# A change to a kernel

A Trainium2 kernel in raw Bass. Each change is traced through the code before it is run; then its result is given, and at the end why.

## The inputs

From the reference program:

~~~python
kernel_name = 'mk_gps_d2_gnn_r8_9a125d'
~~~

The reference program's inputs, by name, type and shape:

~~~text
x: float32 [384, 1024]
src: int32 [6144]
dst: int32 [6144]
edge_type_5: int32 [6144]
L0_gnn_edge_type_weights: float32 [4]
L0_gnn_wq: float32 [1024, 1024]
L0_gnn_bq: float32 [1024]
L0_gnn_wk: float32 [1024, 1024]
L0_gnn_bk: float32 [1024]
L0_gnn_wv: float32 [1024, 1024]
L0_gnn_bv: float32 [1024]
L0_gnn_wiq: float32 [1024, 1024]
L0_gnn_biq: float32 [1024]
L0_gnn_wik: float32 [1024, 1024]
L0_gnn_bik: float32 [1024]
L0_gnn_wiv: float32 [1024, 1024]
L0_gnn_biv: float32 [1024]
L0_gnn_wo: float32 [1024, 1024]
L0_gnn_bo: float32 [1024]
L0_mix_Wq: float32 [1024, 512]
L0_mix_Wk: float32 [1024, 512]
L0_mix_Wv: float32 [1024, 512]
L0_mix_Wo: float32 [512, 1024]
L0_mix_bo: float32 [1024]
L0_ffn_w1: float32 [512, 1024]
L0_ffn_b1: float32 [512]
L0_ffn_w2: float32 [1024, 512]
L0_ffn_b2: float32 [1024]
L1_gnn_W1: float32 [1024, 512]
L1_gnn_b1: float32 [512]
L1_gnn_Wg: float32 [4, 1024, 1]
L1_gnn_bg: float32 [4, 1]
L1_mix_Wq: float32 [1024, 1024]
L1_mix_bq: float32 [1024]
L1_mix_Wk: float32 [1024, 1024]
L1_mix_bk: float32 [1024]
L1_mix_Wv: float32 [1024, 1024]
L1_mix_bv: float32 [1024]
L1_mix_Wp: float32 [1024, 1024]
L1_mix_bp: float32 [1024]
L1_ffn_gate_W: float32 [1024, 8]
L1_ffn_W1: float32 [8, 1024, 256]
L1_ffn_b1: float32 [8, 256]
L1_ffn_W2: float32 [8, 256, 1024]
L1_ffn_b2: float32 [8, 1024]
~~~

## The kernel

This version passes the check below. Parts that the changes do not touch are left out, as marked.

~~~python
import concourse.bass as bass
from concourse import mybir
import math
from contextlib import ExitStack
F32 = mybir.dt.float32
F32R = mybir.dt.float32r
BF16 = mybir.dt.bfloat16
F16 = mybir.dt.float16
I32 = mybir.dt.int32
U32 = mybir.dt.uint32
ALU = mybir.AluOpType
ACT = mybir.ActivationFunctionType
X = mybir.AxisListType.X
P = 128
N = 384
NT = N // P
D = 1024
KD = D // P
H0, DH = 16, 64
HID = 512
KH = HID // P
E = 6144
EC = E // P
NTYPE = 4
HOPS = 4
EXPERTS, EHID = 8, 256
HALF = 512
EPS = 1e-5
CLIP = 1e-5
ROUND = 12582912.0
NO_EDGE = -1.0e30
LATER = 4096.0
GROUPS = EC // 4
LATE, BEHIND = 5, 9
RAW, RING, AHEAD = 3, 4, 3
TILED = RING
ROWS = {}
_at = 0
for _n, _l in (("biv", D), ("bo", D), ("mix_bo", D), ("ffn_b1", HID), ("ffn_b2", D), ("gnn_b1", HID),
               ("wg0", D), ("bk", D), ("wg1", D), ("bv", D), ("wg2", D), ("bq", D), ("wg3", D), ("bp", D)):
    ROWS[_n] = (_at, _l)
    _at += _l
ROW_ORDER = list(ROWS)
ROW_SLOTS = 3
def whole(*names):
    return {n: (slot, ((n, 0, ROWS[n][1]),)) for n, slot in names}
LOADS = {**whole(("biv", 0), ("ffn_b1", 1), ("gnn_b1", 2), ("wg0", 0)),
         "bqk0": (1, (("bq", 0, HALF), ("bk", 0, HALF))), **whole(("wg1", 2), ("bv", 0), ("wg2", 1)),
         "bqk1": (2, (("bq", HALF, D), ("bk", HALF, D))), **whole(("wg3", 1))}
COLS = {"v1": 0, "q1": 8, "k1": 16, "q2": 24, "k2": 32, "e1": 40}
def schedule():
    steps, units = [], []
    def unit(name, i):
        steps.append(("unit", len(units), name, i))
        units.append((name, i))
    def run(name, a, b):
        for i in range(a, b):
            unit(name, i)
    steps.append(("transpose", "xn1"))
    first = [("v1", i) for i in range(KD)] + [("mk", i) for i in range(4)] + [("v2", i) for i in range(8)] + [("mv", i) for i in range(4)]
    for n, u in enumerate(first):
        unit(*u)
# ... lines 63 to 73 left out
    steps.append(("mix0_qT", (0, 1)))
    run("q1", 6, 7)
    steps.append(("mix0_qT", (2, 3)))
    run("q1", 7, 8)
    steps.append(("mix0_out", (0, 1)))
    run("k1", 0, 1)
    steps.append(("mix0_out", (2, 3)))
    run("k1", 1, 4)
    steps.append(("ffn_abs", 0))
    run("k1", 4, 5)
    steps.append(("ffn_mean", 0))
    run("k1", 5, 7)
    steps.append(("degree",))
    steps.append(("w_cast", 0))
    run("k1", 7, 8)
    steps.append(("norm",))
    unit("k2", 0)
    unit("q2", 0)
    steps.append(("first_k", "q2", 1))
    steps.append(("scores", 0))
    steps.append(("scores", 1))
    steps.append(("exps", 0))
    steps.append(("normalise", 0))
    unit("k2", 1)
    steps.extend([("probs", 0), ("exps", 1), ("normalise", 1)])
    unit("q2", 1)
    steps.append(("attend", 0))
    unit("q2", 2)
    steps.append(("scores", 2))
    for h in range(1, H0):
        steps.append(("probs", h))
        if h + 1 < H0:
            steps.append(("exps", h + 1))
            steps.append(("normalise", h + 1))
        odd = h % 2 == 1 and h // 2 + 2 < KD
# ... lines 109 to 126 left out
    def tiled(name, c, t, a=0, b=TILED):
        return ("tile", name, c, t, a, b)
# ... lines 129 to 138 left out
                  ("h_factor", 2), ("square", 2), ("xn3_T", 0), ("x_out", 1), ("h_round", 2), ("h_T", 2),
                  ("h_ev", 2), ("xn3_hi", 0), ("ffn_o", 2)])
    run("g1", 0, 4)
    steps.extend([("xn3_lo", 0), tiled("g1", 0, 0, 0, 2), ("x_norm", 1),
                  ("ahead_lo",), ("ahead_lo",), ("x_out", 2), ("xn3_T", 1), tiled("g1", 0, 0, 2, 4), ("xn3_hi", 1),
                  ("xn3_lo", 1), tiled("g1", 0, 1, 0, 2), ("x_norm", 2), ("xn3_T", 2), tiled("g1", 0, 1, 2, 4),
                  ("xn3_hi", 2), ("xn3_lo", 2), ("g1_out", 0), tiled("g1", 0, 2, 0, 2), tiled("g1", 0, 2, 2, 4),
                  ("g1_out", 1), ("ahead",), ("ahead",), ("g1_out", 2)])
    def exps(name, c, *tiles):
        return [("soft_exp", name, c, t) for t in tiles]
    def ends(name, c, *tiles):
        return [("soft_end", name, c, t) for t in tiles]
    after = {1: [("hop_dot", 0)], 3: [("hop_row", 0), ("hop_mul", 0)], 4: [("hop_msg", 0), *exps("q", 0, 0)],
             5: [*exps("q", 0, 1), *ends("q", 0, 0)], 6: [("hop_sum", 0), *exps("q", 0, 2), *ends("q", 0, 1), ("hop_dot", 1)],
             7: ends("q", 0, 2), 8: [("hop_row", 1), *exps("k", 0, 0), ("hop_mul", 1)],
             9: [("hop_msg", 1), *exps("k", 0, 1), *ends("k", 0, 0)],
             10: [("queries", 0), *exps("k", 0, 2), *ends("k", 0, 1)],
             11: [("hop_sum", 1), ("queries", 1), *ends("k", 0, 2)], 12: [("hop_dot", 2)],
             14: [("context", 0), ("hop_row", 2), ("hop_mul", 2)], 15: [("hop_msg", 2), ("y", 0, 0)],
             16: [("y", 0, 2), *exps("q", 1, 0), ("hop_sum", 2)],
             17: [*exps("q", 1, 1), *ends("q", 1, 0), ("transpose_y", 0), ("hop_dot", 3)],
             18: [*exps("q", 1, 2), *ends("q", 1, 1)],
             19: [("transpose_y", 1), *ends("q", 1, 2), ("hop_row", 3), ("hop_mul", 3)], 20: [("hop_msg", 3), *exps("k", 1, 0)],
             21: [("queries", 2), *exps("k", 1, 1), *ends("k", 1, 0)], 22: [*exps("k", 1, 2), *ends("k", 1, 1), ("hop_sum", 3)],
             23: [("queries", 3), *ends("k", 1, 2)]}
    n = 0
    for c in range(2):
        for name in ("q", "k", "v"):
            for i in range(4 * c, 4 * c + 4):
                unit(name, i)
                n += 1
                steps.extend(after.get(n, []))
    run("wp", 0, 1)
    steps.extend([("part", 0, 1, "wp", 4), ("context", 1)])
# ... lines 173 to 205 left out
def evacuation_order(steps):
    steps = list(steps)
    for n in range(len(steps) - 1):
        if steps[n][0] == "scores" and steps[n][1] > 1 and steps[n + 1][0] == "unit":
            steps[n], steps[n + 1] = steps[n + 1], steps[n]
    n = steps.index(("scores", 2))
    steps[n - 1], steps[n] = steps[n], steps[n - 1]
    return steps
STEPS, UNITS = schedule()
EVAC_STEPS = evacuation_order(STEPS)
UNIT_OF = {u: n for n, u in enumerate(UNITS)}
FEATURE_MAJOR = {"v1": "xn1", "mk": "xn1", "q1": "xn1", "k1": "xn1", "q2": "q1", "k2": "k1", "e1": "xn4"}
NODE_MAJOR = {"v2": ("v1", 4), "mv": ("xn1", 4), "mq": ("xn1", 4), "wo": ("o", 6), "g1": ("xn3", 4), "k": ("xn3", 4),
              "v": ("xn3", 4), "q": ("xn3", 4), "wp": ("y", 4), "e2": ("h", 8)}
STAGGERED = (("wp", 1), ("e2", 1))
BY_TILE = (("wo", 1), ("g1", 0))
def by_tile(name, i):
    per = NODE_MAJOR[name][1] if name in NODE_MAJOR else 1
    return (name, i // per) in BY_TILE and i % per >= per - TILED
def held(name, i):
    return by_tile(name, i) and (name, i) != ("wo", 12 - TILED)
IN_PARTS = {("wp", 4): 1, ("wp", 1): 2, ("wp", 5): 2}
def plan_banks():
    uses, fulls, where = [0] * 8, [0] * 8, {}
    def product(name, bank, unit=None):
        uses[bank] += 1
        if unit is None:
            fulls[bank] += 1
            where[name] = (bank, uses[bank], None, fulls[bank])
        else:
            where[name] = (bank, uses[bank], "unit", unit + 1)
    single = group = 0
    for s in STEPS:
        kind = s[0]
        if kind == "unit":
            _, u, name, i = s
            if name in FEATURE_MAJOR:
                if name in ("v1", "mk"):
                    product(f"{name}.{i}", i % 3, u)
                elif name in ("q2", "k2"):
                    product(f"{name}.{i}", {("k2", 0): 1, ("k2", 1): 1, ("q2", 0): 4, ("q2", 2): 1}.get((name, i), 0), u)
                else:
                    product(f"{name}.{i}", i % 6 if name == "e1" else single % 6, u)
                    single += 1
            else:
                per = NODE_MAJOR[name][1]
                if i % per == 0:
                    for t in range(NT):
                        b = {("wo", 0): (0, 6, 1), ("e2", 0): (4, 5, 0), ("e2", 8): (1, 2, 3)}.get((name, i), tuple(range(
                            3 * (group % 2), 3 * (group % 2) + 3)))[t]
                        product(f"{name}.{i // per}.{t}", b, UNIT_OF[(name, i + per - 1)] if t == NT - 1 else None)
                    group += 1
        elif kind == "edges":
            q = s[1] + s[2]
            if q < GROUPS and (s[2] or q == 0):
                product(f"keys.{q}", 7 - q % 2)
        elif kind == "transpose":
            for k in range(KD):
                product(f"{s[1]}.{k}", (0, 6, 1, 2, 3, 4, 5, 7)[k] if s[1] == "xn1" else k)
        elif kind == "transpose_y":
            for k in range(2 * s[1], 2 * s[1] + 2):
                product(f"y.{k}", 6 + k % 2)
        elif kind == "degree":
            product("degree", 7)
        elif kind == "norm":
            product("norm", 7)
        elif kind == "mix0_kT":
            for t in s[1]:
# ... lines 274 to 301 left out
        elif kind == "xn3_T":
            for b in range(2):
                product(f"xn3.{s[1]}.{b}", 6 + b)
        elif kind == "hop_row":
            product(f"ai.{s[1]}", 3 * (group % 2) + 2)
        elif kind == "hop_sum":
# ... lines 308 to 327 left out
WHERE = plan_banks()
SOFTMAXES = (("mq", 0), ("q", 0), ("k", 0), ("q", 1), ("k", 1))
def sub_no(name, c, t):
    return NT * SOFTMAXES.index((name, c)) + t + 1
def gps_kernel(nc, weights, x_in, edges, rows, cols, tiny, w1_in, w2_in, gate_in, eb2_in, out):
    with ExitStack() as ctx:
        def sem(name):
            return ctx.enter_context(nc.semaphore(name))
        base = (nc.sbuf_base + 63) // 64 * 64
        fence = ctx.enter_context(nc.sbuf_tensor("fence", [P, (nc.sbuf_usable_end - nc.sbuf_base) // 4 - 16], F32))
        del fence
        def at(name, shape, dt, kib):
            return nc.alloc_sbuf_tensor_at(name, shape, dt, offset=base + int(kib * 1024))
# ... lines 341 to 347 left out
        mask = at("mask", [P, NT, N], F32, MASK)
        count = at("count", [P, NT, N], F32, CNT)
        def pair(name, chunks, width, kib):
            return at(name, [P, 2, chunks, width], F32R, kib)
        TT = {"xn1": pair("xn1T", KD, N, R0), "v1": pair("v1T", KD, N, R1), "q1": pair("q1T", KD, N, R1),
# ... lines 353 to 355 left out
        xn1 = at("xn1_nat", [P, NT, D], F32, R2 + 10)
        edge_i = at("edge_i", [P, 3, EC], I32, R2)
        edge_f = at("edge_f", [P, 3, EC], F32, R2 + 1)
        key = at("key", [P, EC], F32, R3)
        four0 = at("four0", [P, EC], F32, R2 + 2.25)
        cls = at("cls", [P, EC], F32, R2 + 2.5)
        flat = at("flat", [P, EC], F32, R3 + 0.25)
        spare = at("spare", [P, EC], F32, R3 + 0.5)
        beyond = at("beyond", [P, 4], F32, R3 + 0.75)
        beyond_i = at("beyond_i", [P, 4], I32, R3 + 0.78125)
        same = at("same", [P, 2, 4 * P], F32, R3 + 2)
        later = at("later", [P, 7 * P], F32, R3 + 6)
        chosen = at("chosen", [P, EC], F32, R2 + 8)
        key_part = at("key_part", [P, 2, EC], F16, R3 + 1)
        v2f = at("v2f", [P, NT, D], F32, AT + 18)
        v2 = at("v2", [P, 2, NT, D], F32R, R2)
# ... lines 372 to 460 left out
        total = at("total", [P, EC], F32, SMALL + 4.25)
        def table(name):
            return nc.dram_tensor(name, (N * N + 4 * P, 1), F32, kind="Internal").ap()
        def tiles_of(tab):
            return tab[0:N * N].rearrange("(t p m) o -> p t (m o)", p=P, m=N)
        mask_table, count_table = table("mask_table"), table("count_table")
        bank = [ctx.enter_context(nc.psum_tensor(f"bank{b}", [P, 512], F32)) for b in range(8)]
# ... lines 468 to 485 left out
        scattered, summed = sem("scattered"), sem("summed")
        ln_stats, ln_rstd, nat_ready = sem("ln_stats"), sem("ln_rstd"), sem("nat_ready")
        xn1_ready, xn4_ready = sem("xn1_ready"), sem("xn4_ready")
        counted, dis_ready = sem("counted"), sem("dis_ready")
# ... lines 490 to 507 left out
        aij_ready, msg_f, msg_ready = sem("aij_ready"), sem("msg_f"), sem("msg_ready")
# ... lines 509 to 519 left out
        def f(ap):
            return ap.bitcast(F32)
        def out_of(name):
            return bank[WHERE[name][0]]
        def wait_bank(pe, name):
            b, n, _, _ = WHERE[name]
            if n > 1:
                pe.wait_ge(bank_emptied[b], n - 1)
        def wait_full(eng, name):
            b, _, by, n = WHERE[name]
            eng.wait_ge(unit_done if by else bank_full[b], n)
        def full(ins, name):
            ins.then_inc(bank_full[WHERE[name][0]], 1)
        def wait_emptied(eng, name):
            b, n, _, _ = WHERE[name]
            eng.wait_ge(bank_emptied[b], n)
        def emptied(ins, name):
            ins.then_inc(bank_emptied[WHERE[name][0]], 1)
        def wait_unit(eng, name, i):
            eng.wait_ge(unit_done, UNIT_OF[(name, i)] + 1)
        def wait_split(eng, u):
            eng.wait_ge(unit_split, u + 1)
        def row_slot(name):
            slot, landed = LOADS[name][0], 0
            for n, (at_, parts) in LOADS.items():
                landed += 16 * len(parts) * (at_ == slot)
                if n == name:
                    return slot, landed
        def wait_row(eng, name):
            slot, n = row_slot(name)
            eng.wait_ge(row_landed[slot], n)
        def row(name, a=0, b=None):
            return row_sb[:, row_slot(name)[0], a:sum(q - p for _, p, q in LOADS[name][1]) if b is None else b]
        def bcast(ap, shape):
            return ap.unsqueeze(len(shape) - 1).to_broadcast(shape)
        def soft_tile(name, c, t):
            if name == "mq":
                return mqn[:, t]
            return qf[:, t, c * HALF:(c + 1) * HALF] if name == "q" else kf[:, t]
        def heads(ap):
            return ap.rearrange("p (h d) -> p h d", d=DH)
# ... lines 561 to 565 left out
            def load_row(name, free=None):
                if free:
                    free()
                slot, at_ = LOADS[name][0], 0
                for n, a, b in LOADS[name][1]:
                    o = ROWS[n][0]
                    sp.dma_start(row_sb[:, slot, at_:at_ + b - a],
                                 rows[o + a:o + b].partition_broadcast(P)).then_inc(row_landed[slot], 16)
                    at_ += b - a
# ... lines 575 to 625 left out
        def _(pool):
            pn = [0]
            def link(ins):
                pn[0] += 1
                ins.then_inc(p_chain, 1)
                pool.wait_ge(p_chain, pn[0])
# ... lines 632 to 640 left out
            def power(dst, src, scale, n):
                link(pool.tensor_scalar(dst, src, scale, EPS, ALU.mult, ALU.add))
                return pool.tensor_tensor(dst, dst, minus_half[:, 0:n], ALU.pow)
            def norm_power():
                for t in range(NT):
                    pool.wait_ge(ln_stats, NT * lns[0] + t + 1)
                    ins = pool.tensor_tensor(rstd[:, t:t + 1], var[:, t:t + 1], minus_half[:, 0:1], ALU.pow)
                    if lns[0] in (0, 2) and t < NT - 1:
                        link(ins)
                        ins = pool.tensor_scalar(shift[:, 1, t:t + 1], mv[:, t, 0:1], rstd[:, t:t + 1], -1.0, ALU.mult, ALU.mult)
                    ins.then_inc(ln_rstd, 1)
                lns[0] += 1
            def add_row(name, t, dst):
                o, n = ROWS[name]
                return pool.dma_start(dst[:, t], rows[o:o + n].partition_broadcast(P), accum_op=ALU.add)
            def scatter(tab, n, src, **how):
                return pool.indirect_dma_start(tab[:, :], bass.IndirectOffsetOnAxis(ap=place[:, n:n + 1].bitcast(U32), axis=0),
                                               src, None, **how)
            lns = [0]
            norm_power()
            link(pool.memset(mask[:], 8 * NO_EDGE))
            pool.dma_start(tiles_of(mask_table), mask[:]).then_inc(mask_clear, 16)
            link(pool.memset(later[:], LATER))
            pool.affine_select(out=later[:], in_=later[:], compare_op=ALU.is_gt, fill=1.0, base=-3 * P,
                               pattern=[[1, 7 * P]], channel_multiplier=-1).then_inc(consts, 1)
            link(pool.iota(beyond_i[:], pattern=[[P, 4]], base=N * N, channel_multiplier=1))
            pool.tensor_copy(beyond[:], beyond_i[:]).then_inc(consts, 1)
            for t in range(NT):
                ins = pool.iota(place[:, EC + t:EC + t + 1], pattern=[[1, 1]], base=t * P * (N + 1), channel_multiplier=N + 1)
                if t:
                    ins.then_inc(consts, 1)
            link(pool.memset(count[:], 0.0))
            pool.dma_start(tiles_of(count_table), count[:]).then_inc(count_clear, 16)
            for s in STEPS:
                if s == ("edges", 0, 0):
                    pool.wait_ge(consts, 7)
                    pool.wait_ge(count_clear, 16)
                    for q in range(GROUPS):
                        pool.wait_ge(placed, q + 1)
                        if q:
                            pool.wait_ge(summed, 16 * 4 * q)
                        for c in range(4 * q, 4 * q + 4):
                            scatter(count_table, c, total[:, c:c + 1], compute_op=ALU.add).then_inc(summed, 16)
                        if q == 0:
                            pool.wait_ge(mask_clear, 16)
                            pool.wait_ge(w8_ready, 1)
                            for t in range(NT):
                                scatter(mask_table, EC + t, w8[:, 2, NTYPE - 1:NTYPE]).then_inc(scattered, 16)
                            pool.wait_ge(valued, 1)
                        pool.wait_ge(scattered, 16 * (NT + 4 * q))
                        for c in range(4 * q, 4 * q + 4):
                            scatter(mask_table, c, value[:, c:c + 1]).then_inc(scattered, 16)
                    pool.wait_ge(summed, 16 * EC)
                    pool.dma_start(count[:], tiles_of(count_table)).then_inc(counted, 16)
                    pool.wait_ge(scattered, 16 * (NT + EC))
                    pool.dma_start(mask[:], tiles_of(mask_table)).then_inc(mask_ready, 16)
                if s[:2] == ("transpose", "xn4"):
                    lns[0] += 1
                    norm_power()
                if s[0] == "in_stats":
                    t = s[1]
                    pool.wait_ge(in_var, t + 1)
                    link(pool.tensor_scalar(power_in[:, t:t + 1], mv[:, t, 1:2], 1.0 + EPS, EPS * EPS, ALU.mult, ALU.add))
                    pool.tensor_tensor(q_s[:, 1, t:t + 1], power_in[:, t:t + 1], minus_half[:, 0:1], ALU.pow).then_inc(in_power, 1)
                    pool.wait_ge(b2_landed, 16 * NT)
                    pool.dma_start(base2[:, t], base1[:, t], accum_op=ALU.add).then_inc(base2_ready[t], 16)
# ... lines 707 to 712 left out
                    pool.wait_ge(ln_stats, NT + t + 1)
                    link(pool.tensor_tensor(rstd[:, t:t + 1], var[:, t:t + 1], minus_half[:, 0:1], ALU.pow))
                    pool.tensor_scalar(shift[:, 1, t:t + 1], mv[:, t, 0:1], rstd[:, t:t + 1], -1.0, ALU.mult,
                                       ALU.mult).then_inc(ln_rstd, 1)
                if s[0] == "unit" and s[2] == "k2":
                    for r in range(2):
                        if r:
                            wait_emptied(pool, f"k2.{s[3]}")
                        else:
                            pool.wait_ge(k_half, s[3] + 1)
                        own, other = slice(64 * r, 64 * r + 64), slice(64 - 64 * r, 128 - 64 * r)
                        pool.dma_start(f(kcat[other, r]), f(kcat[own, r])).then_inc(k_twice, 16)
                if s[0] == "degree":
                    wait_emptied(pool, "degree")
                    pool.tensor_tensor(dis[:, 1], dis[:, 0], minus_half[:, 0:NT], ALU.pow).then_inc(dis_ready, 1)
                if s[0] == "attend" and s[1] == H0 - 1:
                    pool.wait_ge(x_landed, 16)
                    for t in range(NT):
                        add_row("bo", t, base1).then_inc(bo_added, 16)
                    pool.wait_ge(bo_added, 16 * NT)
                    for t in range(NT):
                        add_row("mix_bo", t, base1).then_inc(base1_ready, 16)
                if s == ("g1_out", NT - 1):
                    for t in range(NT):
                        wait_emptied(pool, f"g1.0.{t}")
# ... lines 738 to 760 left out
        def _(act):
            hi, split = [0], [0]
            def hi_part(dst, src, name=None, bias=0.0):
                if name:
                    wait_full(act, name)
                act.activation(dst, src, ACT.Identity, bias=bias).then_inc(act_hi, 1)
                hi[0] += 1
                if name:
                    hi_at[name] = hi[0]
            def split_unit(u):
                act.wait_ge(raw_landed[u % RAW], 16 * (u // RAW + 1))
                if u >= RING:
                    act.wait_ge(unit_done, u - RING + 1)
                act.activation(w_hi[:, u % RING], raw[:, u % RAW], ACT.Copy).then_inc(hi_split, 1)
            def split_up_to(u):
                for n in range(split[0], min(u + 1, len(UNITS))):
                    split_unit(n)
                    split[0] = n + 1
            def chunk_hi(tname, k, name, col=None):
                b = 0.0 if col is None else bias[:, col:col + 1]
                hi_part(TT[tname][:, 0, k], out_of(name)[:, 0:N], name, b)
            def expert(i):
                wait_full(act, f"e1.{i}")
                if i >= 2:
                    act.wait_ge(h_scaled, 2 * (i - 2) + 2)
                emptied(act.activation(hf[:, i % 2], out_of(f"e1.{i}")[:, 0:N], ACT.Relu,
                                       bias=bias[:, COLS["e1"] + i:COLS["e1"] + i + 1]), f"e1.{i}")
                act.wait_ge(h_scaled, 2 * i + 1)
                hi_part(TT["h_a" if i < KD else "h_b"][:, 0, i % KD], hf[:, i % 2])
            def soft_exp(name, c, t):
                n, nh = sub_no(name, c, t), HALF // DH
                dst = soft_tile(name, c, t)
                src = out_of(f"{name}.{c}.{t}")[:] if name == "mq" else dst
                act.wait_ge(q_max, n)
                if n > NT:
                    act.wait_ge(q_ready, n - NT)
                for j in range(nh):
                    hs = slice(j * DH, (j + 1) * DH)
                    act.activation(dst[:, hs], src[:, hs], ACT.Exp, bias=h8[:, t, j:j + 1],
                                   accum_out=k8[:, t, j:j + 1]).then_inc(q_exp, 1)
# ... lines 801 to 805 left out
            for s in EVAC_STEPS:
# ... lines 807 to 830 left out
                if kind == "unit":
# ... lines 832 to 841 left out
                    if name in ("q2", "k2"):
# ... lines 843 to 845 left out
                        for r in range(2):
                            hs = slice(64 * r, 64 * r + 64)
                            dst = qcat[hs, i % 2, r] if name == "q2" else kcat[hs, r, 0]
                            hi_part(dst, out_of(f"{name}.{i}")[hs, 0:N], f"{name}.{i}",
                                    bias[hs, COLS[name] + i:COLS[name] + i + 1])
                    if name == "mk":
                        act.wait_ge(mk_max, i + 1)
                        emptied(act.activation(ekT[:, i], out_of(f"mk.{i}")[:, 0:N], ACT.Exp, bias=mk_s[:, 0, i:i + 1],
                                               accum_out=mk_s[:, 1, i:i + 1]), f"mk.{i}")
                    if name in NODE_MAJOR and i % NODE_MAJOR[name][1] == NODE_MAJOR[name][1] - 1:
                        c = i // NODE_MAJOR[name][1]
# ... lines 857 to 885 left out
                if kind == "mix0_kT":
                    act.wait_ge(placed, GROUPS)
                    for t in s[1]:
                        hi_part(mkn[:, 0, t], out_of(f"kn.{t}")[:], f"kn.{t}")
# ... lines 890 to 1034 left out
        def _(dve):
            vn, hi, split, late = [0], [0], [0], []
            def link(ins):
                vn[0] += 1
                ins.then_inc(v_chain, 1)
                dve.wait_ge(v_chain, vn[0])
            def note(ins):
                vn[0] += 1
                ins.then_inc(v_chain, 1)
            def noted():
                dve.wait_ge(v_chain, vn[0])
            def lo_part(dst, src, hi_ap, name=None, col=None):
                hi[0] += 1
                dve.wait_ge(act_hi, hi[0])
                if col is None:
                    ins = dve.tensor_tensor(dst, src, f(hi_ap), ALU.subtract)
                else:
                    ins = dve.scalar_tensor_tensor(dst, src, bias[:, col:col + 1], f(hi_ap), ALU.add, ALU.subtract)
                if name:
                    emptied(ins, name)
                return ins
            def split_unit(u):
                dve.wait_ge(hi_split, u + 1)
                dve.tensor_tensor(w_lo[:, u % RING], raw[:, u % RAW], f(w_hi[:, u % RING]),
                                  ALU.subtract).then_inc(unit_split, 1)
            def split_up_to(u):
                for n in range(split[0], min(u + 1, len(UNITS))):
                    split_unit(n)
                    split[0] = n + 1
            def chunk_lo(tname, k, name, col=None):
                t = TT[tname]
                lo_part(t[:, 1, k], out_of(name)[:, 0:N], t[:, 0, k], name, col)
            lns = [0]
            def half_stats(src, t, c):
                note(dve.bn_stats(stats[:, t, c], src[:, t, c * HALF:(c + 1) * HALF]))
            def tile_stats(t):
                noted()
                note(dve.bn_aggr(mv[:, t], stats[:, t]))
                noted()
                dve.tensor_scalar(var[:, t:t + 1], mv[:, t, 1:2], EPS, None, ALU.add).then_inc(ln_stats, 1)
                lns[0] += 1
            def layer_norm(src, dst, t):
                n = (lns[0] - 1) // NT * NT + t + 1
                dve.wait_ge(ln_rstd, n)
                dve.wait_ge(ln_stats, n)
                dve.tensor_scalar(dst[:, t], src[:, t], mv[:, t, 0:1], rstd[:, t:t + 1], ALU.subtract,
                                  ALU.mult).then_inc(nat_ready, NT)
# ... lines 1082 to 1109 left out
            def quant_rows(q, t, least):
                one = slice(t, t + 1)
                link(dve.tensor_scalar(q[:, 3, one], q[:, 2, one], least, 1.0 / 127.0, ALU.max, ALU.mult))
                link(dve.reciprocal(q[:, 5, one], q[:, 3, one]))
            def quant_back(q, w, t):
                one = slice(t, t + 1)
                note(dve.scalar_tensor_tensor(q[:, 6, one], q[:, 3, one], w_s[:, 1, w:w + 1], q[:, 1, one], ALU.mult, ALU.mult))
            def wo_out(c, t):
                pr = f"wo.{c}.{t}"
                sl = slice(c * HALF, (c + 1) * HALF)
                dve.wait_ge(base1_ready, 16 * NT)
                wait_full(dve, pr)
                emptied(dve.tensor_tensor_reduce(out=base1[:, t, sl], in0=out_of(pr)[:], in1=base1[:, t, sl],
                                                 scale=1.0, scalar=-3.0e38, op0=ALU.add, op1=ALU.max,
                                                 accum_out=span[:, 0, c, t:t + 1]), pr)
                wait_emptied(dve, pr)
                half_stats(base1, t, c)
            def wo_min(c, t):
                note(dve.tensor_reduce(span[:, 1, c, t:t + 1], base1[:, t, c * HALF:(c + 1) * HALF], X, ALU.min))
            def expert_split(i):
                e = i // 2
                tile = TT["h_a"] if i < KD else TT["h_b"]
                wait_emptied(dve, f"e1.{i}")
                if i % 2 == 0:
                    wait_full(dve, f"cw.{e}")
                dve.tensor_tensor(hf[:, i % 2], hf[:, i % 2], out_of(f"cw.{e}")[:, 0:N], ALU.mult).then_inc(h_scaled, 1)
                dve.wait_ge(h_scaled, 2 * i + 1)
                hi[0] += 1
                dve.wait_ge(act_hi, hi[0])
                dve.tensor_tensor(tile[:, 1, i % KD], hf[:, i % 2], f(tile[:, 0, i % KD]), ALU.subtract).then_inc(h_scaled, 1)
            def dead_edges(q, first=0, end=4):
                pr = f"keys.{q}"
                wait_full(dve, pr)
                for j in range(first, end):
                    c = 4 * q + j
                    ins = dve.scalar_tensor_tensor(same[:, c % 2], out_of(pr)[:], key[:, c:c + 1],
                                                   later[:, (3 - j) * P:(7 - j) * P], ALU.is_equal, ALU.mult,
                                                   accum_out=total[:, c:c + 1])
                    if j == 3:
                        emptied(ins, pr)
# ... lines 1150 to 1152 left out
            def edge_group(q):
                noted()
                sl = slice(4 * q, 4 * q + 4)
                link(dve.scalar_tensor_tensor(spare[:, sl], total[:, sl], LATER, beyond[:], ALU.is_ge, ALU.mult))
                dve.tensor_tensor(place[:, sl], spare[:, sl], flat[:, sl], ALU.max).then_inc(placed, 1)
            dve.wait_ge(edges_landed, 16)
# ... lines 1159 to 1162 left out
            link(dve.tensor_scalar(four0[:], edge_f[:, 2], 0.0, 4.0, ALU.is_equal, ALU.mult))
            note(dve.scalar_tensor_tensor(flat[:], edge_f[:, 0], float(N), edge_f[:, 1], ALU.mult, ALU.add))
            note(dve.scalar_tensor_tensor(cls[:], edge_f[:, 2], -1.0, four0[:], ALU.add, ALU.add))
            for t in range(NT):
                dve.wait_ge(x_tile[t], 16)
# ... lines 1168 to 1172 left out
            for s in EVAC_STEPS:
# ... lines 1174 to 1206 left out
                if kind == "transpose_y":
                    for k in range(2 * s[1], 2 * s[1] + 2):
                        chunk_lo("y", k, f"y.{k}")
                if kind == "degree":
                    wait_full(dve, "degree")
                    emptied(dve.tensor_scalar(dis[:, 0], out_of("degree")[:, 0:2 * NT:2], 1.0, None, ALU.max), "degree")
                if kind == "norm":
                    wait_full(dve, "norm")
                    for t in range(NT):
                        ins = dve.scalar_tensor_tensor(count[:, t], count[:, t], dis[:, 1, t:t + 1], out_of("norm")[:, 0:N],
                                                       ALU.mult, ALU.mult)
                        if t == NT - 1:
                            emptied(ins, "norm")
                if kind == "unit":
                    _, u, name, i = s
                    if u + AHEAD < len(UNITS) and not held(name, i) and (name, i) != ("k2", 1):
                        if name in NODE_MAJOR and (name, (i + 1) / NODE_MAJOR[name][1] - 1) in STAGGERED:
                            late.append(u + AHEAD)
                        else:
                            split_up_to(u + AHEAD)
                    if name in ("v1", "q1", "k1"):
                        chunk_lo(name, i, f"{name}.{i}", COLS[name] + i)
                    if name in ("q2", "k2"):
                        for r in range(2):
                            hi[0] += 1
                            dve.wait_ge(act_hi, hi[0])
# ... lines 1233 to 1243 left out
                    if (name, i) == ("q", 0):
                        wait_emptied(dve, f"ffn_o.{NT - 1}.1")
                        dve.memset(f(ctx1[:]), 0.0).then_inc(ctx_f, 1)
                        dve.tensor_copy(v_hi[:, :, :, P:P + 2].rearrange("p t j c -> p (t j) c"),
                                        ones[:, 0:2 * NT * KH].rearrange("p (j c) -> p j c", c=2)).then_inc(v_ones, 1)
                    if name == "mk":
                        wait_full(dve, f"mk.{i}")
                        dve.tensor_reduce(mk_s[:, 0, i:i + 1], out_of(f"mk.{i}")[:, 0:N], X, ALU.max,
                                          negate=True).then_inc(mk_max, 1)
                    if name in NODE_MAJOR and i % NODE_MAJOR[name][1] == NODE_MAJOR[name][1] - 1:
# ... lines 1254 to 1303 left out
                if kind == "mix0_context":
                    wait_emptied(dve, "mk.3")
                    link(dve.reciprocal(mk_s[:, 2], mk_s[:, 1]))
                    wait_full(dve, "mix_context")
# ... lines 1308 to 1376 left out
                if kind == "in_stats":
                    t = s[1]
                    wo_out(1, t)
                    noted()
                    dve.bn_aggr(mv[:, t], stats[:, t]).then_inc(in_var, 1)
                if kind == "in_amax":
# ... lines 1383 to 1385 left out
                    dve.wait_ge(in_var, t + 1)
                    noted()
                    note(dve.scalar_tensor_tensor(q_s[:, 2, one], span[:, 0, 0, one], span[:, 0, 1, one], mean, ALU.max, ALU.subtract))
                    link(dve.scalar_tensor_tensor(q_s[:, 4, one], span[:, 1, 0, one], span[:, 1, 1, one], mean, ALU.min, ALU.subtract))
                    link(dve.scalar_tensor_tensor(q_s[:, 2, one], q_s[:, 4, one], -1.0, q_s[:, 2, one], ALU.mult, ALU.max))
# ... lines 1391 to 1401 left out
                if kind == "hn":
                    t = s[1]
                    pr = f"ffn_h.{t}"
                    wait_row(dve, "ffn_b1")
                    noted()
                    wait_full(dve, pr)
                    emptied(dve.scalar_tensor_tensor(hn[:, t], out_of(pr)[:], q_s[:, 6, t:t + 1], row("ffn_b1"),
                                                     ALU.mult, ALU.add), pr)
                if kind == "h_max":
                    t = s[1]
                    dve.wait_ge(h_gelu, t + 1)
                    note(dve.tensor_reduce(h_s[:, 2, t:t + 1], hn[:, t], X, ALU.max, apply_absolute_value=True))
                if kind == "h_factor":
                    t = s[1]
                    noted()
                    link(dve.tensor_scalar(h_s[:, 3, t:t + 1], h_s[:, 2, t:t + 1], CLIP * math.sqrt(EPS), 1.0 / 127.0, ALU.max, ALU.mult))
                    dve.reciprocal(h_s[:, 5, t:t + 1], h_s[:, 3, t:t + 1]).then_inc(h_factored, 1)
                if kind == "x_out":
# ... lines 1420 to 1422 left out
                    dve.wait_ge(base2_ready[t], 16)
                    noted()
                    for c in range(2):
                        pr = f"ffn_o.{t}.{c}"
# ... lines 1427 to 1440 left out
                if kind == "g1_out":
# ... lines 1442 to 1446 left out
                    lo_part(g2[:, 1, t], g[:, t], g2[:, 0, t]).then_inc(g_ready, 1)
                if kind == "hop_dot":
                    n = s[1]
                    for t in range(NT):
                        wait_emptied(dve, f"hop.{n - 1}.{t}" if n else f"g1.0.{t}")
                    wait_row(dve, f"wg{n}")
                    for t in range(NT):
                        for j in range(2):
                            dve.wait_ge(v_chain, vn[0] - (t + j > 0))
                            note(dve.tensor_tensor_reduce(out=gjunk[:, j], in0=g[:, t], in1=row(f"wg{n}", j * HID, (j + 1) * HID),
                                                          scale=1.0, scalar=0.0, op0=ALU.mult, op1=ALU.add,
                                                          accum_out=aij[:, j, t:t + 1]))
                    noted()
                    dve.tensor_scalar(aij[:, 1], aij[:, 1], tiny_sb[:, 4 + n:5 + n], None, ALU.add).then_inc(aij_ready, 1)
                if kind == "hop_mul":
                    wait_emptied(dve, f"ai.{s[1]}")
                    dve.tensor_tensor(msg[:], msg[:], count[:], ALU.mult).then_inc(msg_f, 1)
                if kind == "hop_msg":
                    n = s[1]
                    dve.wait_ge(msg_f, n + 1)
                    lo_part(msg2[:, 1], msg[:], msg2[:, 0]).then_inc(msg_ready, 1)
                if kind == "hop_sum":
                    n = s[1]
                    for t in range(NT):
                        pr = f"hop.{n}.{t}"
                        if n == 0:
                            dve.wait_ge(x1_added, 16 * NT)
                        wait_full(dve, pr)
# ... lines 1475 to 1479 left out
                if kind == "context":
                    dve.wait_ge(ctx_f, 1)
                    for b in range(2):
# ... lines 1483 to 1487 left out
                        for r in range(2):
                            hs = slice(64 * r, 64 * r + 64)
                            note(dve.tensor_tensor(ctx1[hs, 1, js, hs], src[hs, :, hs], f(ctx1[hs, 0, js, hs]), ALU.subtract))
                            ins = dve.tensor_tensor(ctx1[hs, 1, js, P + r], src[hs, :, P], f(ctx1[hs, 0, js, P + r]),
                                                    ALU.subtract)
                            if r == 1:
                                emptied(ins, pr)
                            else:
                                note(ins)
                if kind == "queries":
                    for j in range(2 * s[1], 2 * s[1] + 2):
# ... lines 1499 to 1561 left out
        def _(pe):
            HI, LO = 0, 1
            PASSES = ((HI, HI), (HI, LO), (LO, HI))
            HIGH_FIRST = {("v1", 0): (((HI, HI),), ((LO, HI),), ((HI, LO),)), ("v1", 1): (((HI, HI),), ((HI, LO),), ((LO, HI),)),
                          ("e1", 0): (((HI, HI), (LO, HI)), ((HI, LO),))}
            def products(dst, terms):
                last = None
                for n, (a, b) in enumerate(terms):
                    for m, (pa, pb) in enumerate(PASSES):
                        last = pe.matmul(dst, a(pa), b(pb), start=(n == 0 and m == 0),
                                         stop=(n == len(terms) - 1 and m == 2))
                return last
            def transposes(name, srcs):
                wait_bank(pe, name)
                for n, src in enumerate(srcs):
                    last = pe.transpose(out_of(name)[:, n * P:(n + 1) * P], src, ident[:])
                full(last, name)
            def spread(name, col):
                wait_bank(pe, name)
                for t in range(NT):
                    last = pe.matmul(out_of(name)[:, t * P:(t + 1) * P], col(t).to_broadcast([P, P]), ident[:],
                                     start=True, stop=True)
                full(last, name)
# ... lines 1585 to 1587 left out
            def keys(q):
                pr = f"keys.{q}"
                wait_bank(pe, pr)
                for j in range(4):
                    c = 4 * q + j
                    for h in range(2):
                        last = pe.matmul(out_of(pr)[:, j * P:(j + 1) * P], key_part[:, h, c:c + 1].to_broadcast([P, P]),
                                         ident_h[:], start=(h == 0), stop=(h == 1))
                full(last, pr)
            for s in STEPS:
                kind = s[0]
                if kind == "edges":
                    q = s[1] + s[2]
                    if q < GROUPS and (s[2] or q == 0):
                        keys(q)
                if kind == "transpose":
# ... lines 1604 to 1615 left out
                if kind == "transpose_y":
                    pe.wait_ge(y_ready, (NT + 1) * (s[1] // 2 + 1))
                    for k in range(2 * s[1], 2 * s[1] + 2):
                        transposes(f"y.{k}", [qf[:, t, k * P:(k + 1) * P] for t in range(NT)])
                if kind == "degree":
                    pe.wait_ge(counted, 16)
                    wait_bank(pe, "degree")
                    for c in range(NT):
                        for r in range(NT):
                            last = pe.matmul(out_of("degree")[:, 2 * c:2 * c + 2], count[:, r, c * P:(c + 1) * P], ones[:, 0:2],
                                             start=(r == 0), stop=(r == NT - 1))
                    full(last, "degree")
# ... lines 1628 to 1729 left out
                if kind == "mix0_kT":
                    wait_emptied(pe, "mk.3")
                    for t in s[1]:
                        transposes(f"kn.{t}", [ekT[:, j, t * P:(t + 1) * P] for j in range(KH)])
# ... lines 1734 to 1951 left out
def kernel(**inputs):
# ... lines 1953 to 1956 left out
    def feature_major(w):
        k, m = w.shape
        return w.reshape(k // P, P, m // P, P).transpose(2, 1, 0, 3).reshape(-1, P, D)
    def node_major(w):
        k, m = w.shape
        return w.reshape(k // (2 * P), 2, P, m // HALF, HALF).transpose(3, 0, 2, 1, 4).reshape(m // HALF, k // (2 * P), P, D)
# ... lines 1963 to 1991 left out
    args = [nc.dram_tensor(n, v.shape, mybir.dt.from_np(v.dtype), kind="ExternalInput").ap() for n, v in arrays.items()]
    args.append(nc.dram_tensor("out", (N, D), F32, kind="ExternalOutput").ap())
# ... lines 1994 to 1996 left out
~~~

## The check

Each version is built for the chip and then run in the instruction-level simulator with its race detector on. The run must end, and the outputs must be finite and agree with the reference within bounds. A version can fail by a data race, a semaphore race, a deadlock, NaN or inf, wrong values, a read of memory that it has not written, or a refusal by the build. The simulator fills memory that was never written with NaN and refuses most reads of bytes that still belong to an earlier tile.

## Change 1, to the kernel above

~~~diff
--- before.py
+++ after.py
@@ -31,6 +31,7 @@
 NO_EDGE = -1.0e30
 LATER = 4096.0
 GROUPS = EC // 4
+BEHIND_K2 = 3
 LATE, BEHIND = 5, 9
 RAW, RING, AHEAD = 3, 4, 3
 TILED = RING
@@ -83,10 +84,8 @@
     run("k1", 4, 5)
     steps.append(("ffn_mean", 0))
     run("k1", 5, 7)
-    steps.append(("degree",))
     steps.append(("w_cast", 0))
     run("k1", 7, 8)
-    steps.append(("norm",))
     unit("k2", 0)
     unit("q2", 0)
     steps.append(("first_k", "q2", 1))
@@ -148,7 +147,7 @@
         return [("soft_exp", name, c, t) for t in tiles]
     def ends(name, c, *tiles):
         return [("soft_end", name, c, t) for t in tiles]
-    after = {1: [("hop_dot", 0)], 3: [("hop_row", 0), ("hop_mul", 0)], 4: [("hop_msg", 0), *exps("q", 0, 0)],
+    after = {1: [("degree",), ("hop_dot", 0)], 2: [("norm",)], 3: [("hop_row", 0), ("hop_mul", 0)], 4: [("hop_msg", 0), *exps("q", 0, 0)],
              5: [*exps("q", 0, 1), *ends("q", 0, 0)], 6: [("hop_sum", 0), *exps("q", 0, 2), *ends("q", 0, 1), ("hop_dot", 1)],
              7: ends("q", 0, 2), 8: [("hop_row", 1), *exps("k", 0, 0), ("hop_mul", 1)],
              9: [("hop_msg", 1), *exps("k", 0, 1), *ends("k", 0, 0)],
@@ -241,7 +240,7 @@
             _, u, name, i = s
             if name in FEATURE_MAJOR:
                 if name in ("v1", "mk"):
-                    product(f"{name}.{i}", i % 3, u)
+                    product(f"{name}.{i}", i % 3 + 3 * (name == "mk"), u)
                 elif name in ("q2", "k2"):
                     product(f"{name}.{i}", {("k2", 0): 1, ("k2", 1): 1, ("q2", 0): 4, ("q2", 2): 1}.get((name, i), 0), u)
                 else:
@@ -656,6 +655,11 @@
             def scatter(tab, n, src, **how):
                 return pool.indirect_dma_start(tab[:, :], bass.IndirectOffsetOnAxis(ap=place[:, n:n + 1].bitcast(U32), axis=0),
                                                src, None, **how)
+            def add_counts(q):
+                if q:
+                    pool.wait_ge(summed, 16 * 4 * q)
+                for c in range(4 * q, 4 * q + 4):
+                    scatter(count_table, c, total[:, c:c + 1], compute_op=ALU.add).then_inc(summed, 16)
             lns = [0]
             norm_power()
             link(pool.memset(mask[:], 8 * NO_EDGE))
@@ -677,10 +681,8 @@
                     pool.wait_ge(count_clear, 16)
                     for q in range(GROUPS):
                         pool.wait_ge(placed, q + 1)
-                        if q:
-                            pool.wait_ge(summed, 16 * 4 * q)
-                        for c in range(4 * q, 4 * q + 4):
-                            scatter(count_table, c, total[:, c:c + 1], compute_op=ALU.add).then_inc(summed, 16)
+                        if q < GROUPS - BEHIND_K2:
+                            add_counts(q)
                         if q == 0:
                             pool.wait_ge(mask_clear, 16)
                             pool.wait_ge(w8_ready, 1)
@@ -690,8 +692,6 @@
                         pool.wait_ge(scattered, 16 * (NT + 4 * q))
                         for c in range(4 * q, 4 * q + 4):
                             scatter(mask_table, c, value[:, c:c + 1]).then_inc(scattered, 16)
-                    pool.wait_ge(summed, 16 * EC)
-                    pool.dma_start(count[:], tiles_of(count_table)).then_inc(counted, 16)
                     pool.wait_ge(scattered, 16 * (NT + EC))
                     pool.dma_start(mask[:], tiles_of(mask_table)).then_inc(mask_ready, 16)
                 if s[:2] == ("transpose", "xn4"):
@@ -722,6 +722,11 @@
                             pool.wait_ge(k_half, s[3] + 1)
                         own, other = slice(64 * r, 64 * r + 64), slice(64 - 64 * r, 128 - 64 * r)
                         pool.dma_start(f(kcat[other, r]), f(kcat[own, r])).then_inc(k_twice, 16)
+                    if 0 < s[3] <= BEHIND_K2:
+                        add_counts(GROUPS - BEHIND_K2 - 1 + s[3])
+                    if s[3] == BEHIND_K2 + 1:
+                        pool.wait_ge(summed, 16 * EC)
+                        pool.dma_start(count[:], tiles_of(count_table)).then_inc(counted, 16)
                 if s[0] == "degree":
                     wait_emptied(pool, "degree")
                     pool.tensor_tensor(dis[:, 1], dis[:, 0], minus_half[:, 0:NT], ALU.pow).then_inc(dis_ready, 1)
@@ -1217,6 +1222,8 @@
                                                        ALU.mult, ALU.mult)
                         if t == NT - 1:
                             emptied(ins, "norm")
+                        else:
+                            note(ins)
                 if kind == "unit":
                     _, u, name, i = s
                     if u + AHEAD < len(UNITS) and not held(name, i) and (name, i) != ("k2", 1):
@@ -1459,6 +1466,9 @@
                     noted()
                     dve.tensor_scalar(aij[:, 1], aij[:, 1], tiny_sb[:, 4 + n:5 + n], None, ALU.add).then_inc(aij_ready, 1)
                 if kind == "hop_mul":
+                    if s[1] == 0:
+                        wait_emptied(dve, "norm")
+                        noted()
                     wait_emptied(dve, f"ai.{s[1]}")
                     dve.tensor_tensor(msg[:], msg[:], count[:], ALU.mult).then_inc(msg_f, 1)
                 if kind == "hop_msg":
~~~

### Trace

1. The diff, in order.
 - `BEHIND_K2 = 3` is new.
 - `("degree",)` and `("norm",)` leave the k1 run and become `after[1]` (ahead of `hop_dot 0`) and `after[2]`. They use bank 7, `count` and `dis`.
 - `mk` products move from bank `i % 3` to `i % 3 + 3`.
 - `add_counts(q)` is new on Pool, with semaphore `summed`, the `total` and `place` columns, and `count_table`.
 - The edges loop adds only groups below 9. The `summed` wait and the load of `count` leave it.
 - Pool's k2 unit adds groups at units 1 to 3 and loads `count` at unit 4.
 - DVE `norm` notes its first two writes.
 - `hop_mul 0` waits for `norm` emptied and for `noted()`.

2. Group arithmetic. `EC = 6144/128 = 48` and `GROUPS = 12`. The edges loop runs `add_counts` for q = 0..8. k2 unit 1 gives 12-3-1+1 = 9, unit 2 gives 10, unit 3 gives 11. Every group is added once. k2 has units up to 7, as `KD = 8`, so `s[3] == 4` is met.

3. Is each accumulate ordered against the one before? At q = 0 there is no wait, and `count_clear` is already at 16. At q = 1 the wait is 64, which is all of group 0. At q = 9 it is 576 = 16·36, all that was issued, and q = 11 waits for 704. The load waits for 768 = 16·48. The Trainium skill's DMA engine page says that an accumulate beside another access of the same bytes must wait for the earlier DMA's semaphore. Each wait here asks for the total of everything issued so far, so no partial fill from a later group can meet it.

4. What went with the removed block? The `summed` wait and the `count` load reappear together. The loop still waits `placed >= q+1` for every q to 11, so `place` and the matching group are ready before k2. The mask path keeps its own `scattered` waits and does not read `count_table`. The printed reader of `counted` is PE's `pe.wait_ge(counted, 16)` in `degree`, now much later in STEPS.

5. Do `total` and `place` survive until k2 unit 3? `total` is at `SMALL + 4.25`, outside the R3 area that holds `flat`, `spare`, `same` and `later`. The placement of `place` and of the other small tensors is left out, as is the writer `dead_edges` in part. No printed line writes either buffer after the edges. This stays a residual doubt.

6. The `count` buffer: memset, clear-DMA, then the load. The edges block still runs `pool.wait_ge(count_clear, 16)`, so the old DMA read is over before the load writes. PE reads `count` only after `counted`.

7. Can Pool's extra waits close a cycle? At k2 unit 1 Pool issues both kcat copies, then waits on DMAs that it issued itself. Those need nothing from PE. The next k2 copy is delayed, but each delay ends. Unit 4 waits likewise on DMAs. No cycle is found here.

8. Run the new `degree`/`norm` chain. PE does unit q0, then waits for `counted`, set long before. It takes bank 7 after its previous use, fills it, then does q1. DVE after q0 waits for the fill, writes `dis[:, 0]` and empties the bank. Pool, past `g1_out`, waits for that and raises `dis_ready`. DVE goes on with `hop_dot 0` and q1, then waits for `norm`. PE's `norm` code is left out; its required order is DVE degree, Pool power, PE spread, DVE norm, each later in STEPS. PE's q1 needs weights whose splits DVE issues before the degree wait. Pool's printed wait for `g1.0.t` needs evacuations that precede q0. The chain is acyclic in the printed lines.

9. Does bank 7 numbering follow the move? `plan_banks` walks STEPS, so `degree` and `norm` get use numbers after `xn3.2.1`, which is in bank 6+1 = 7, and before later users. PE waits for `n-1` emptied and consumers wait for their own fill count. Removing the old uses lowers the intermediate numbers consistently, because all names read `WHERE`. Neither step is a unit, so `single`, `group` and the unit indices are unchanged. The swaps in `evacuation_order` look only at scores and units.

10. The mk banks: mk.0..3 now take 3, 4, 5, 3. Before them, xn1.4, xn1.5 and xn1.6 used banks 3, 4 and 5; after them v2 group 0 takes 0, 1, 2 and group 1 takes 3, 4, 5. mk.3 comes after mk.0 in bank 3, as they formerly shared bank 0. DVE reads the max, ACT waits `mk_max >= i+1`, then reads and empties. So the two readers never overlap in a bank. v2.0 in bank 0 now follows v1.6, and its wait comes from `WHERE`.

11. `mix0_context` waits only for mk.3 emptied, then reads all four sums. Those are written by ACT activations in order, and the Trainium skill's PSUM page calls the ScalarE queue strict FIFO. The semaphore name moves to bank 3, but the value again identifies mk.3 after mk.0. mk.1 and mk.2 were on other banks before and still are. Nothing weakens.

12. Is `hop_mul 0` safe against the in-place `norm` writes? t = 0 and t = 1 raise `v_chain`, and t = 2 raises bank 7's emptied count. `hop_mul 0` waits for both kinds before it reads all of `count`. The VectorE page warns that same-engine read-after-write needs a semaphore, and these are those semaphores. Later hops follow the first. Apart from PE's `degree`, which moves with it, `count` has no other printed reader between the old and new positions of `norm`.

13. Do the new notes upset `hop_dot`? `hop_dot 0` comes before `norm`, at `after[1]`; its wait `vn[0] - (t + j > 0)` sees none of `norm`'s notes. `hop_dot 1` at `after[6]` starts with a wait for the full `vn[0]`, with both notes counted. One engine raises `v_chain` in program order.

14. Does `norm` still read live operands? `dis[:, 1]` is written by Pool just before. `ones` is still read at q0 for `v_ones`, and `ident` for the y transposes, so both are alive. `minus_half` serves Pool in the later norms. The placement of `dis` is left out.

15. Weighing: no fault is found. The riskiest new access is `hop_mul 0` reading `count` soon after `norm`, closed by `wait_emptied(dve, "norm")` with `noted()`. The remaining risk is an unseen alias of `total` or `place`, whose lives are longer now, or of `dis`, whose life comes later now. The forecast is a pass.

Verdict before the run: it passes the check (chance of passing: 80 in 100).

### Result

The version passed the check. It also gave the right result on a Trainium2 chip.

## Why change 1 passed

A near version failed with a data race:

~~~text
RaceCondition: Single-core race (core 0)
READ(count_55) without proper synchronization with prior op WRITE(count_55) which is DVE instruction #658, but this READ is only synchronized with DVE instructions through #656.
Prior Instruction I-3595 : DVE TensorScalarPtr wait:S[bank_full7]>=40 out=[dt.float32@count_55_set:[[1152, 128], [1, 384]]] in=[dt.float32@count_55_set:[[1152, 128], [1, 384]], dt.float32@dis_157_set+3:[[6, 128], [1, 1]], dt.float32@bank7_set:[[512, 128], [1, 384]]] op0=AluOpType.mult reverse0=False op1=AluOpType.mult reverse1=False apply_transpose=False is_tensor_scalar_addr=False is_scalar_tensor_tensor=True is_tensor_tensor_scan=False negate_second_output=False 
[cut]
~~~

From that version to this one:

~~~diff
--- before.py
+++ after.py
@@ -1223,4 +1223,6 @@
                         if t == NT - 1:
                             emptied(ins, "norm")
+                        else:
+                            note(ins)
                 if kind == "unit":
                     _, u, name, i = s
@@ -1465,4 +1467,7 @@
                     dve.tensor_scalar(aij[:, 1], aij[:, 1], tiny_sb[:, 4 + n:5 + n], None, ALU.add).then_inc(aij_ready, 1)
                 if kind == "hop_mul":
+                    if s[1] == 0:
+                        wait_emptied(dve, "norm")
+                        noted()
                     wait_emptied(dve, f"ai.{s[1]}")
                     dve.tensor_tensor(msg[:], msg[:], count[:], ALU.mult).then_inc(msg_f, 1)
~~~

The change moves `norm`, which rewrites `count[:, t]` in place on DVE, close to `hop_mul 0`, which reads all of `count[:]` on DVE. Before, the two stood far apart, with the whole attention part between them. Now only one unit and `hop_row 0` lie between, since `hop_dot 0` comes before `norm`. DVE program order alone does not make the read safe: the Trainium skill's VectorE page says a same-engine read after write needs a semaphore.

Three writes must be covered. `emptied(ins, "norm")` is attached to t = 2, the last of the three. The added `else: note(ins)` signals t = 0 and t = 1 on `v_chain`. In `hop_mul`, `wait_emptied(dve, "norm")` and `noted()` wait for both kinds.

The near version lacks these lines. Its message says a READ of `count_55` is not synchronized with DVE instruction #658, a WRITE of `count_55`, only with those through #656. The prior instruction multiplies `count` by a `dis` column and `bank7`, which is a `norm` write. The reader is cut from the message; `hop_mul 0` is likely, being the printed DVE read that the missing waits guard.

The trace in hindsight. The forecast was right. Step 12 decided it: it names the three in-place writes, the two semaphores that carry them, and the wait before the read. Step 13 shows that the new notes leave `hop_dot 0` alone.

Step 8 rested on PE's left-out `norm` code, and steps 5 and 14 on left-out tensor placements. The pass settles, for the simulator, the doubts about `total`, `place` and `dis`, and the chip gave the right result as well.

To carry over. When an in-place rewrite of a buffer is moved nearer to its reader on the same VectorE queue, check that every one of its writes is covered by a semaphore that the reader waits on, or by an explicit drain.
